# A change to a kernel

A Trainium2 kernel in raw Bass. Each change is traced through the code before it is run; then its result is given, and at the end why.

## The inputs

The reference program's inputs, by name, type and shape:

~~~text
L0_attn_x: float32 [16, 256, 128]
L0_attn_Wq: float32 [128, 128]
L0_attn_Wk: float32 [128, 128]
L0_attn_Wv: float32 [128, 128]
L0_attn_Wp: float32 [128, 128]
L0_attn_bp: float32 [128]
L0_attn_conv_w: float32 [128, 3]
L0_attn_conv_b: float32 [128]
L0_ffn_router_w: float32 [128, 8]
L0_ffn_router_b: float32 [8]
L0_ffn_gate_w: float32 [8, 128, 344]
L0_ffn_up_w: float32 [8, 128, 344]
L0_ffn_down_w: float32 [8, 344, 128]
L0_ffn_sh_gate_w: float32 [128, 344]
L0_ffn_sh_up_w: float32 [128, 344]
L0_ffn_sh_down_w: float32 [344, 128]
~~~

## The kernel

This version passes the check below. Parts that the changes do not touch are left out, as marked.

~~~python
from contextlib import ExitStack
import numpy as np
import concourse.bass as bass
from concourse import mybir
F32 = mybir.dt.float32
F32R = mybir.dt.float32r
I32 = mybir.dt.int32
ALU = mybir.AluOpType
ACT = mybir.ActivationFunctionType
AX = mybir.AxisListType
P = 128
NORM_VAR = 3
class Turn:
    def __init__(self, n, k, r, least):
        self.n, self.k, self.r, self.least = n, k, r, least
# ... lines 16 to 24 stand in the diff
                n = s - d
# ... lines 26 to 43 stand in the diff
    def link(self, ins):
        self.n = self.n + 1
        ins.then_inc(self.sem, 1)
        self.eng.wait_ge(self.sem, self.n)
def build(nc, x, wqT, wkvT, wpT, bp, conv_w, conv_b, router_w, router_b,
          gate_w, up_w, down_w, sh_gate_w, sh_up_w, sh_down_w, out, slots, pair_out):
    B, S, D = x.shape
    NT = B * S // P
    G = 4
    NG = NT // G
    GT = G * P
    BG = GT // S
    TB = S // P
    HEADS = 16
    HD = D // HEADS
    E, _, F = gate_w.shape
    FC = [P, P, F - 2 * P]
    NC = len(FC)
    TILES = NT * 2 + E
    REC = D + 4
    GU = 2 * F
    WCOLS = 2 * GU + NC * 2 * P
    TOK = NT * P
    EPS = 1e-5
    assert D == P and len(FC) == 3 and 0 < FC[2] <= P and TILES % 8 == 0
    with ExitStack() as ctx:
        def sb(name, shape, dt=F32):
            return ctx.enter_context(nc.sbuf_tensor(name, shape, dt))
        def sem(name):
            return ctx.enter_context(nc.semaphore(name))
        acc = sb("acc", [P, NT, D])
        rec = sb("rec", [P, NT, REC])
        xT = sb("xT", [P, NT * P])
        W = sb("W", [P, E + 1, WCOLS], F32R)
        stage = sb("stage", [P, 2, GU + NC * P])
        split = sb("split", [P, 8192], F32R)
        work = sb("work", [P, 8392])
        ident = sb("ident", [P, P])
        head_rows = sb("head_rows", [P, HEADS])
        head_block = sb("head_block", [P, HEADS, HD])
        before = sb("before", [P, P])
# ... lines 85 to 87 left out
        wp_sb = sb("wp_sb", [P, D])
# ... lines 89 to 95 left out
        same_expert = sb("same_expert", [P, E, NT])
        expert_id = sb("expert_id", [P, E])
        tile_expert = sb("tile_expert", [P, TILES], I32)
        slot_lo = sb("slot_lo", [P, NT], I32)
        slot_hi = sb("slot_hi", [P, NT], I32)
        tile_no = sb("tile_no", [P, TILES])
        mv = sb("mv", [P, NT, 2])
        small = sb("small", [P, 14, NT])
        cols = sb("cols", [P, 6, E])
        counts_i = sb("counts_i", [P, 2, E], I32)
        dest = sb("dest", [P, 8], I32)
        wslot = sb("wslot", [P, 8])
        meta = sb("meta", [P, 6, 4])
# ... lines 109 to 126 stand in the diff
                if len(shape) == 2:
                    return v.rearrange("p (a b) -> p a b", a=shape[0])
                return v
# ... lines 130 to 146 stand in the diff
        ex = take(NT, E)
        first = take(NT, E)
        second = take(NT, E)
# ... lines 150 to 158 stand in the diff
        silu_s = take(2, GT)
        h_s = take(2, GT)
        y_s = take(G, D)
        take = area(work)
        FP = NC * P
# ... lines 164 to 167 left out
        xs = stage[:, :, :].rearrange("p a b -> p (a b)")[:, 0:8 * REC].rearrange("p (t w) -> p t w", w=REC)
        take = area(split)
        xh_s = take(2, GT)
        xl_s = take(2, GT)
        hh_s = take(2 * NC, GT)
        hl_s = take(2 * NC, GT)
        take = area(split)
        xh_e = take(2, D)
# ... lines 176 to 178 left out
        def w_gu(e, part, which):
            a = part * GU + which * F
            return W[:, e, a:a + F]
# ... lines 182 to 187 stand in the diff
        masks_ready = sem("masks_ready")
        pad_ready = sem("pad_ready")
        slots_cleared = sem("slots_cleared")
# ... lines 191 to 197 stand in the diff
        bias_added = sem("bias_added")
        xT_mm = sem("xT_mm")
        xT_out = sem("xT_out")
# ... lines 201 to 208 left out
        routed = sem("routed")
        tiles_ready = sem("tiles_ready")
        spread = sem("spread")
        xr_in = [sem(f"xr_in{j}") for j in range(2)]
        q_mm = sem("q_mm")
        kv_mm = sem("kv_mm")
# ... lines 215 to 217 left out
        v_act = sem("v_act")
        q_ready = sem("q_ready")
        k_ready = sem("k_ready")
# ... lines 221 to 224 left out
        attn_ready = sem("attn_ready")
        atT_mm = sem("atT_mm")
        loc_act = sem("loc_act")
        conv_step = sem("conv_step")
        loc_ready = sem("loc_ready")
        at_ready = sem("at_ready")
        proj_mm = sem("proj_mm")
        proj_added = sem("proj_added")
# ... lines 233 to 236 left out
        sh_h = sem("sh_h")
        sh_hh = sem("sh_hh")
        sh_hl = sem("sh_hl")
        sh_y_mm = sem("sh_y_mm")
# ... lines 241 to 244 left out
        xs_in = [sem(f"xs_in{j}") for j in range(2)]
        ex_xT_mm = sem("ex_xT_mm")
        ex_xh = sem("ex_xh")
        ex_xl = sem("ex_xl")
        ex_gu_mm = sem("ex_gu_mm")
# ... lines 250 to 255 left out
        ex_y_act = sem("ex_y_act")
        meta_step = sem("meta_step")
        meta_ready = sem("meta_ready")
# ... lines 259 to 264 stand in the diff
        fin_ready = sem("fin_ready")
        stored = sem("stored")
        block = ctx.enter_context(nc.Block())
# ... lines 268 to 272 left out
        def _(sp):
            for g in range(NG):
                sp.dma_start(acc[:, G * g:G * g + G, :], x_rows[:, G * g:G * g + G, :]).then_inc(x_in[g], 16)
            def load_weights(gate, up, down, k):
                sp.dma_start(stage[:, k, 0:F], gate).then_inc(stage_in[k], 16)
                sp.dma_start(stage[:, k, F:GU], up).then_inc(stage_in[k], 16)
                d = stage[:, k, GU:].rearrange("p (c w) -> p c w", c=NC)
                sp.dma_start(d[:, 0:2, :], down[0:2 * P, :].rearrange("(c p) w -> p c w", p=P)).then_inc(stage_in[k], 16)
                sp.dma_start(d[0:FC[2], 2, :], down[2 * P:F, :]).then_inc(stage_in[k], 16)
            sp.wait_ge(stage_clear, 1)
            load_weights(sh_gate_w, sh_up_w, sh_down_w, 0)
            load_weights(gate_w[0], up_w[0], down_w[0], 1)
# ... lines 285 to 303 stand in the diff
                if t.past(2):
                    sp.wait_ge(ex_xT_mm, 4 * t.n - 4)
                    sp.sem_inc(sp_loads, 1)
                    sp.wait_ge(meta_ready, t.n - 1)
                    sp.sem_inc(sp_loads, 1)
                sp.dma_start(xs[:, 4 * t.k:4 * t.k + 4, :],
                             slot_rows[:, bass.ds(t.n * 4, 4), :]).then_inc(xs_in[t.k], 16)
            pipeline(sp, TILES // 4, 0, 2, xs_load)
            for j in range(4):
                sp.wait_ge(y_sent[j], 16 * TILES // 4)
            pair = pair_out.rearrange("(t p) d -> p t d", p=P)
            Q = NT // 4
            for j in range(4):
                sp.dma_start(xT[:, j * Q * P:(j + 1) * Q * P].rearrange("p (t d) -> p t d", d=D),
                             pair[:, j * Q:(j + 1) * Q, :]).then_inc(pair_in[j], 16)
                sp.dma_start(rec[:, j * Q:(j + 1) * Q, 0:D],
                             pair[:, NT + j * Q:NT + (j + 1) * Q, :]).then_inc(pair_in[j], 16)
            for j in range(4):
                sp.wait_ge(fin_ready, j + 1)
                sp.dma_start(out_rows[:, j * Q:(j + 1) * Q, :], acc[:, j * Q:(j + 1) * Q, :]).then_inc(stored, 16)
            sp.wait_ge(stored, 64)
        @block.gpsimd
        def _(pool):
            c = Chain(pool, pool_const)
            pool.memset(stage[:, :, GU + 2 * P:], 0.0).then_inc(stage_clear, 1)
            c.link(pool.memset(ident[:, :], 0.0))
            c.link(pool.affine_select(out=ident[:, :], in_=ident[:, :], compare_op=ALU.not_equal, fill=1.0,
                                      base=0, pattern=[[-1, P]], channel_multiplier=1))
# ... lines 332 to 337 left out
            c.link(pool.affine_select(out=head_rows[:, :], in_=head_rows[:, :], compare_op=ALU.is_ge, fill=0.0,
                                      base=0, pattern=[[-HD, HEADS]], channel_multiplier=1))
            c.link(pool.affine_select(out=head_rows[:, :], in_=head_rows[:, :], compare_op=ALU.is_ge, fill=0.0,
                                      base=HD - 1, pattern=[[HD, HEADS]], channel_multiplier=-1))
            pool.tensor_copy(head_block[:, :, :], head_rows[:, :].unsqueeze(2).to_broadcast([P, HEADS, HD]))
            c.link(pool.memset(before[:, :], 1.0))
            c.link(pool.affine_select(out=before[:, :], in_=before[:, :], compare_op=ALU.is_gt, fill=0.0,
                                      base=0, pattern=[[1, P]], channel_multiplier=-1))
# ... lines 346 to 348 left out
            pool.iota(expert_id[:, :], [[1, E]], base=0, channel_multiplier=0, **exact)
            pool.iota(tile_no[:, :], [[1, TILES]], base=0, channel_multiplier=0, **exact)
            pool.iota(slot_id[:, :], [[P, TILES]], base=0, channel_multiplier=1, **exact)
            pool.memset(vb[:, :, D:D + 1], 1.0)
# ... lines 353 to 363 stand in the diff
                               ALU.add).then_inc(bias_added, 1)
            pool.wait_ge(routed, 1)
            pool.wait_ge(slots_cleared, 16)
            for t in range(NT):
                for at in (slot_lo, slot_hi):
                    pool.indirect_dma_start(out=slots, out_offset=bass.IndirectOffsetOnAxis(ap=at[:, t:t + 1], axis=0),
                                            in_=rec[:, t, :], in_offset=None).then_inc(spread, 16)
            def send(turn):
                t = turn(0)
                pool.wait_ge(ex_y, t.n + 1)
                pool.sem_inc(sends, 1)
                pool.indirect_dma_start(out=pair_out,
                                        out_offset=bass.IndirectOffsetOnAxis(ap=dest[:, t.k:t.k + 1], axis=0),
                                        in_=y_buf[:, t.k % 4, :], in_offset=None).then_inc(y_sent[t.k % 4], 16)
            pipeline(pool, TILES, 0, 8, send)
        @block.tensor
        def _(pe):
            pe.wait_ge(masks_ready, 1)
            pe.wait_ge(consts_in, 16 * N_CONST)
            def norm_step(turn):
                if t := turn(0):
                    pe.wait_ge(xn_ready, t.n + 1)
                    if t.past(2):
                        pe.wait_ge(xT_out, t.n - 1)
                    for j in range(G):
                        m = nc.tensor.transpose(PS[:, t.k, j * P:(j + 1) * P], rec[:, t.n * G + j, 0:D], ident[:, :])
                    m.then_inc(xT_mm, 1)
                if t := turn(1):
                    pe.wait_ge(xT_out, t.n + 1)
                    if t.past(2):
                        pe.wait_ge(lg_out, t.n - 1)
                    nc.tensor.matmul(PS[0:E, 2 + t.k, :], router_sb[:, :], xT[:, bass.ds(t.n * GT, GT)],
                                     start=True, stop=True).then_inc(lg_mm, 1)
                if t := turn(2):
                    pe.wait_ge(lg_out, t.n + 1)
                    for j in range(G):
                        m = nc.tensor.matmul(PS[:, 4, bass.ds((t.n * G + j) * E, E)], lgT[:, t.k, j * P:(j + 1) * P],
                                             ident[0:E, 0:E], start=True, stop=True)
                    m.then_inc(logits_mm, 1)
            pipeline(pe, NG, 2, 2, norm_step, loop=False)
            def count_tokens():
                pe.wait_ge(chosen_ready, 1)
                m = chosen.rearrange("p t e -> p (t e)")
                nc.tensor.matmul(PS[:, 6, 0:NT * E], before[:, :], m, start=True, stop=True)
                nc.tensor.matmul(PS[:, 6, NT * E:2 * NT * E], ones[:, :], m, start=True, stop=True).then_inc(counts_mm, 1)
            def attention_step(turn):
# ... lines 410 to 428 stand in the diff
                    if t.past(1):
                        pe.wait_ge(kvm_ready, t.n)
                    for j in range(G):
                        b, i = j // TB, j % TB
                        m = nc.tensor.matmul(PS[:, 3, b * (D + 1):(b + 1) * (D + 1)], kb[:, t.k * G + j, :],
# ... lines 434 to 446 stand in the diff
                    if t.past(1):
                        pe.wait_ge(attn_ready, t.n)
                    for j in range(G):
                        w = D + HEADS
                        m = nc.tensor.matmul(PS[:, 4 + j // 2, (j % 2) * w:(j % 2 + 1) * w],
# ... lines 452 to 459 stand in the diff
                nc.tensor.matmul(out_ap, lh, rl, start=False, stop=False)
                return nc.tensor.matmul(out_ap, ll, rh, start=False, stop=True)
            def shared_step(turn):
                gu, y = turn(1), turn(2)
                for c in range(NC):
                    if gu:
                        par = (gu.k + c) % 2
                        if c == 0:
                            pe.wait_ge(sh_xl, gu.n + 1)
                        if gu.past(1) or c >= 2:
                            pe.wait_ge(sh_h, gu.n * NC + c - 1)
                        for which in range(2):
                            a = which * F + c * P
                            m = products(PS[0:FC[c], 2 * which + par, :],
# ... lines 474 to 480 stand in the diff
                        for j in range(G):
                            m = down(PS[:, 4 + 2 * y.k + j // 2, (j % 2) * 2 * P:(j % 2 + 1) * 2 * P], w_down(E),
                                     lambda c, h, j=j: (hh_s, hl_s)[h][0:FC[c], y.k * NC + c, j * P:(j + 1) * P])
                        m.then_inc(sh_y_mm, 1)
            def down(out_ap, wd, hidden):
                for c in range(NC):
                    nc.tensor.matmul(out_ap, hidden(c, 0), wd[0:FC[c], c, :], start=(c == 0), stop=False)
# ... lines 488 to 507 stand in the diff
                    p = t.k % 2
                    g, u = PS[:, p, 0:F], PS[:, 2 + p, 0:F]
                    nc.tensor.matmul(g, xh_e[:, p, :], w[:, 0:F], start=True, stop=False)
                    nc.tensor.matmul(g, xh_e[:, p, :], w[:, GU:GU + F], start=False, stop=False)
                    nc.tensor.matmul(u, xh_e[:, p, :], w[:, F:GU], start=True, stop=False)
# ... lines 513 to 518 stand in the diff
                        pe.wait_ge(ex_hl, t.n - 1)
                    p = t.k % 2
                    for c in range(NC):
# ... lines 522 to 528 stand in the diff
                    p = t.k % 2
                    down(PS[:, 7, 0:2 * P], wd,
                         lambda c, h, p=p: (hh_e, hl_e)[h][0:FC[c], p, c * P:(c + 1) * P]).then_inc(ex_y_mm, 1)
            pipeline(pe, TILES, 3, 8, expert_step)
        @block.scalar
        def _(act):
            for dst, src in ((wq_sb, wqT), (wkv_sb, wkvT), (wp_sb, wpT), (cw, conv_w), (router_sb, router_w)):
                act.dma_start(dst[:, :], src).then_inc(consts_in, 16)
# ... lines 537 to 548 stand in the diff
                if t := turn(0):
                    act.wait_ge(xT_mm, t.n + 1)
                    nc.scalar.copy(xT[:, bass.ds(t.n * GT, GT)], PS[:, t.k, :]).then_inc(xT_out, 1)
                if t := turn(1):
                    act.wait_ge(lg_mm, t.n + 1)
# ... lines 554 to 572 stand in the diff
                    if t.past(2):
# ... lines 574 to 594 stand in the diff
                    if t.past(2):
                        act.wait_ge(sh_gu_mm, NC * (t.n - 1))
                    nc.scalar.copy(xh_s[:, t.k, :], xT[:, bass.ds(t.n * GT, GT)]).then_inc(sh_xh, 1)
                gu, y = turn(1), turn(2)
                for c in range(NC):
                    if gu:
                        par, m = (gu.k + c) % 2, gu.n * NC + c
                        act.wait_ge(sh_gu_mm, m + 1)
# ... lines 603 to 632 stand in the diff
                    if t.past(2):
                        act.wait_ge(ex_y_mm, t.n - 1)
                    nc.scalar.copy(hh_e[:, p, :], PS[:, 4 + p, 0:FP]).then_inc(ex_hh, 1)
                if t := turn(3):
# ... lines 637 to 639 left out
                    if t.past(2):
# ... lines 641 to 643 left out
            pipeline(act, TILES, 3, 8, expert_step)
        @block.vector
        def _(dve):
            V = nc.vector
            for g in range(NG):
                dve.wait_ge(x_in[g], 16)
                for j in range(G):
                    m = V.bn_stats(stats[:, g * G + j, :], acc[:, g * G + j, :])
            c = Chain(dve, ln_step)
            c.link(m)
            for t in range(NT):
# ... lines 655 to 657 left out
            c.link(V.tensor_scalar(veps, mv[:, :, 1], EPS, None, ALU.add))
            assert c.n == NORM_VAR
# ... lines 660 to 663 left out
            c.link(V.tensor_scalar(t1, t2, -0.5, 1.5, ALU.mult, ALU.add))
            c.link(V.tensor_tensor(rstd, r, t1, ALU.mult))
            with dve.Fori(0, NG) as g:
                for j in range(G):
                    t = g * G + j
                    m = V.tensor_scalar(rec[:, bass.ds(t, 1), 0:D], acc[:, bass.ds(t, 1), :],
                                        mv[:, bass.ds(t, 1), 0], rstd[:, bass.ds(t, 1)], ALU.subtract, ALU.mult)
                m.then_inc(xn_ready, 1)
            c = Chain(dve, rt_step)
            def by_token(v):
                return v.unsqueeze(2).to_broadcast([P, NT, E])
            def by_expert(v):
                return v.unsqueeze(1).to_broadcast([P, NT, E])
# ... lines 677 to 679 left out
            dve.wait_ge(logits_mm, NG)
            c.link(V.tensor_tensor(L, PS[:, 4, 0:NT * E].rearrange("p (t e) -> p t e", e=E), by_expert(rbias[:, :]), ALU.add))
            c.link(V.tensor_reduce(m1, L, AX.X, ALU.max))
            V.tensor_tensor(ex, L, by_token(m1), ALU.subtract).then_inc(shifted, 1)
            def largest(values, m, i, mask):
                c.link(V.tensor_tensor(tmp, values, by_token(m), ALU.is_equal))
                c.link(V.tensor_scalar(tmp, tmp, -float(E), float(E), ALU.mult, ALU.add))
                c.link(V.tensor_tensor(tmp, tmp, by_expert(expert_id[:, :]), ALU.add))
# ... lines 688 to 693 left out
            V.tensor_tensor(chosen, first, second, ALU.add).then_inc(chosen_ready, 1)
# ... lines 695 to 698 left out
            for mask, p in ((first, p1), (second, p2)):
                c.link(V.tensor_tensor(tmp, ex, mask, ALU.mult))
                c.link(V.tensor_reduce(p, tmp, AX.X, ALU.add))
            c.link(V.scalar_tensor_tensor(t1, p1, 1e-20, p2, ALU.add, ALU.add))
# ... lines 703 to 709 left out
            c.link(V.tensor_tensor(rec[:, :, D + 2], p1, p2, ALU.add))
            c.link(V.tensor_tensor(p1, w1, t2, ALU.mult))
            c.link(V.tensor_tensor(p2, w2, t1, ALU.mult))
            c.link(V.tensor_tensor(rec[:, :, D + 3], p1, p2, ALU.add))
            dve.wait_ge(counts_mm, 1)
            c.link(V.tensor_copy(totals, PS[:, 6, NT * E:2 * NT * E].rearrange("p (t e) -> p e t", e=E)))
            flat = "p e t -> p (e t)"
            c.link(V.tensor_tensor_scan(upto.rearrange(flat), same_expert[:, :, :].rearrange(flat),
                                        totals.rearrange(flat), 0.0, ALU.mult, ALU.add))
            n_tiles, ends, base = cols[:, 0, :], cols[:, 1, :], cols[:, 2, :]
            c.link(V.tensor_scalar(counts_i[:, 0, :], upto[:, :, NT - 1], float(P - 1), None, ALU.add))
# ... lines 721 to 723 left out
            c.link(V.tensor_tensor_scan(ends, ones[:, 0:E], n_tiles, 0.0, ALU.mult, ALU.add))
            c.link(V.tensor_tensor(base, ends, n_tiles, ALU.subtract))
            c.link(V.tensor_scalar(base, base, float(P), None, ALU.mult))
            c.link(V.tensor_tensor(upto, upto, totals, ALU.subtract))
            c.link(V.tensor_tensor(upto, upto, base.unsqueeze(2).to_broadcast([P, E, NT]), ALU.add))
            c.link(V.tensor_tensor(pos, PS[:, 6, 0:NT * E].rearrange("p (t e) -> p t e", e=E),
                                   upto.rearrange("p e t -> p t e"), ALU.add))
            c.link(V.tensor_tensor(pos, pos, chosen, ALU.mult))
            c.link(V.tensor_reduce(hi, pos, AX.X, ALU.max))
            c.link(V.tensor_reduce(lo, pos, AX.X, ALU.add))
            c.link(V.tensor_tensor(lo, lo, hi, ALU.subtract))
            V.tensor_copy(rec[:, :, D + 1], hi)
            V.tensor_copy(slot_hi[:, :], hi)
            V.tensor_copy(slot_lo[:, :], lo).then_inc(routed, 1)
            at, nxt = L2.rearrange("p t e -> p (t e)")[:, 0:TILES], L.rearrange("p t e -> p (t e)")[:, 0:TILES]
            c.link(V.tensor_scalar(at, tile_no[:, :], ends[:, 0:1], None, ALU.is_ge))
            for e in range(1, E - 1):
                c.link(V.scalar_tensor_tensor(nxt, tile_no[:, :], ends[:, e:e + 1], at, ALU.is_ge, ALU.add))
                at, nxt = nxt, at
            V.tensor_copy(tile_expert[:, :], at).then_inc(tiles_ready, 1)
            dve.wait_ge(tiles_ready, 1)
            dve.wait_ge(bias_added, 1)
            num_psum = [PS[:, 4 + b, 0:2 * (D + HEADS)].rearrange("p (t w) -> p t w", t=2) for b in range(2)]
            seq = "p (b s) -> p b s"
            def attention_step(turn):
                if t := turn(1):
                    dve.wait_ge(loc_act, t.n + 1)
                    l3 = loc[:, t.k, :].rearrange(seq, s=S)
                    x3 = xT[:, bass.ds(t.n * GT, GT)].rearrange(seq, s=S)
                    V.scalar_tensor_tensor(l3[:, :, 1:S], x3[:, :, 0:S - 1], cw[:, 0:1], l3[:, :, 1:S],
                                           ALU.mult, ALU.add).then_inc(conv_step, 1)
# ... lines 755 to 769 stand in the diff
                        dve.wait_ge(num_mm, t.n - 1)
                    st = PS[:, 3, 0:BG * (D + 1)].rearrange("p (b w) -> p b w", b=BG)
                    km = kvm[:, t.k * BG:(t.k + 1) * BG, :]
                    V.tensor_tensor(km[:, :, 0:D], st[:, :, 0:D], head_block[:, :, :].rearrange("p h d -> p (h d)")
                                    .unsqueeze(1).to_broadcast([P, BG, D]), ALU.mult)
# ... lines 775 to 787 stand in the diff
                        m = V.tensor_scalar(den[:, 2 * b:2 * b + 2, :], num_psum[b][:, :, D:D + HEADS], 1e-6, None, ALU.max)
                    m.then_inc(num_step, 1)
                    dve.wait_ge(num_step, 2 * t.n + 1)
                    V.reciprocal(rden, den).then_inc(num_step, 1)
                    dve.wait_ge(num_step, 2 * t.n + 2)
                    if t.past(1):
                        dve.wait_ge(atT_mm, t.n)
                    for b in range(2):
                        m = V.tensor_tensor(attn[:, 2 * b:2 * b + 2, :].rearrange("p t (h d) -> p t h d", d=HD),
                                            num_psum[b][:, :, 0:D].rearrange("p t (h d) -> p t h d", d=HD),
# ... lines 798 to 810 stand in the diff
                        dve.wait_ge(sh_silu, m + 1)
# ... lines 812 to 828 stand in the diff
            def slot_data(t):
                dve.wait_ge(xs_in[t.k // 4], 16 * (t.r + 1))
                n0 = (2 * t.r + t.k // 4) * LINKS
                c = Chain(dve, meta_step, n0)
                is_hi, not_hi, a, b, is_pad, d = (meta[:, i, :] for i in range(6))
                m4 = xs[:, t.k:t.k + 4, :]
                token, high, wl, wh = (m4[:, :, D + i] for i in range(4))
                ids = slot_id[:, bass.ds(t.n, 4)]
                c.link(V.tensor_tensor(is_hi, high, ids, ALU.is_equal))
                c.link(V.tensor_tensor(not_hi, high, ids, ALU.not_equal))
                c.link(V.tensor_tensor(a, is_hi, wh, ALU.mult))
                c.link(V.tensor_tensor(b, not_hi, wl, ALU.mult))
                c.link(V.tensor_tensor(wslot[:, t.k:t.k + 4], a, b, ALU.add))
                c.link(V.scalar_tensor_tensor(d, is_hi, float(TOK), token, ALU.mult, ALU.add))
                c.link(V.tensor_scalar(is_pad, high, 0.0, None, ALU.is_lt))
                c.link(V.tensor_tensor(is_pad, is_pad, ids, ALU.mult))
                V.tensor_tensor(dest[:, t.k:t.k + 4], d, is_pad, ALU.add).then_inc(meta_ready, 1)
            def expert_step(turn):
                if t := turn(0):
                    dve.wait_ge(ex_xh, t.n + 1)
                    p = t.k % 2
                    V.tensor_tensor(xl_e[:, p, :], PS[:, 6, 0:P], xh_e[:, p, :].bitcast(F32),
                                    ALU.subtract).then_inc(ex_xl, 1)
                if t := turn(1):
                    p = t.k % 2
                    dve.wait_ge(ex_silu, t.n + 1)
                    if t.past(2):
                        dve.wait_ge(ex_hT_mm, t.n - 1)
                    V.tensor_tensor(h_e[:, p, 0:F], PS[:, 2 + p, 0:F], silu_e[:, p, :], ALU.mult).then_inc(ex_h, 1)
                if t := turn(2):
                    p = t.k % 2
                    dve.wait_ge(ex_hh, t.n + 1)
                    V.tensor_tensor(hl_e[:, p, :], PS[:, 4 + p, 0:FP], hh_e[:, p, :].bitcast(F32),
                                    ALU.subtract).then_inc(ex_hl, 1)
                if t := turn(3):
# ... lines 864 to 867 left out
                    if t.past(4):
                        dve.wait_ge(y_sent[t.k % 4], 16 * (2 * t.r + t.k // 4))
                    V.scalar_tensor_tensor(y_buf[:, t.k % 4, :], PS[:, 7, 0:P],
                                           wslot[:, t.k:t.k + 1], y_half[:, p, :], ALU.mult, ALU.add).then_inc(ex_y, 1)
            pipeline(dve, TILES, 3, 8, expert_step)
            Q = NT // 4
            for j in range(4):
                dve.wait_ge(pair_in[j], 32)
                a = acc[:, j * Q:(j + 1) * Q, :]
                V.tensor_tensor(a, a, xT[:, j * Q * P:(j + 1) * Q * P].rearrange("p (t d) -> p t d", d=D),
                                ALU.add).then_inc(fin_step, 1)
                dve.wait_ge(fin_step, j + 1)
                V.tensor_tensor(a, a, rec[:, j * Q:(j + 1) * Q, 0:D], ALU.add).then_inc(fin_ready, 1)
# ... lines 881 to 891 left out
        return nc.dram_tensor(name, a.shape, mybir.dt.from_np(a.dtype), kind="ExternalInput").ap()
# ... lines 893 to 905 left out
~~~

## The check

Each version is built for the chip and then run in the instruction-level simulator with its race detector on. The run must end, and the outputs must be finite and agree with the reference within bounds. A version can fail by a data race, a semaphore race, a deadlock, NaN or inf, wrong values, a read of memory that it has not written, or a refusal by the build. The simulator fills memory that was never written with NaN and refuses most reads of bytes that still belong to an earlier tile.

## Change 1, to the kernel above

~~~diff
--- before.py
+++ after.py
@@ -16,9 +16,9 @@
     def past(self, depth):
         if isinstance(self.n, int):
             return self.n >= depth
-        assert self.least >= depth - 1
+        assert self.least >= depth
         return True
-def pipeline(eng, total, lag, ring, step, between=None, loop=True):
+def pipeline(eng, total, lag, ring, step, between=None, loop=True, peeled=1):
     def at(s, r, k, least):
         def turn(d):
             if isinstance(s, int):
@@ -26,18 +26,16 @@
                 return Turn(n, n % ring, n // ring, n) if 0 <= n < total else None
             return Turn(s - d, (k - d) % ring, r + (k - d) // ring, least - d)
         return turn
-    for s in range(ring if loop else total):
-        step(at(s, 0, s, s))
+    for s in range(peeled * ring if loop else total):
+        step(at(s, 0, s % ring, s))
         if between and s == 0:
             between()
     if loop:
-        rounds(eng, total, ring, step, at)
+        with eng.Fori(peeled, total // ring) as r:
+            for k in range(ring):
+                step(at(r * ring + k, r, k, peeled * ring + k))
     for s in range(total, total + lag):
-        step(at(s, 0, 0, s))
-def rounds(eng, total, ring, step, at):
-    with eng.Fori(1, total // ring) as r:
-        for k in range(ring):
-            step(at(r * ring + k, r, k, ring + k))
+        step(at(s, 0, s % ring, s))
 class Chain:
     def __init__(self, eng, sem, start=0):
         self.eng, self.sem, self.n = eng, sem, start
@@ -109,18 +107,6 @@
         def area(base):
             at = [0]
             def take(*shape):
-                n = 1
-                for d in shape:
-                    n *= d
-                v = base[:, at[0]:at[0] + n]
-                at[0] += n
-                if len(shape) == 2:
-                    return v.rearrange("p (a b) -> p a b", a=shape[0])
-                return v
-            return take
-        def area(base):
-            at = [0]
-            def take(*shape):
                 n = int(np.prod(shape))
                 v = base[:, at[0]:at[0] + n]
                 at[0] += n
@@ -130,17 +116,15 @@
             return take
         take = area(work)
         xr = take(2, GT)
-        relu_q = take(GT)
-        relu_k = take(GT)
         qT = take(2, GT)
         kb = take(2 * G, D)
         vb = take(2 * G, D + 1)
+        loc = take(2, GT)
+        routing_at = 4 * 2 * GT + 2 * G * (D + 1)
         den = take(G, HEADS)
         rden = take(G, HEADS)
-        routing_at = 4 * 2 * GT + 2 * G * (D + 1) + 2 * G * HEADS
         kvm = take(2 * BG, D + HEADS)
         attn = take(G, D)
-        loc = take(2, GT)
         atT = take(2, GT)
         take = area(work[:, routing_at:])
         L = take(NT, E)
@@ -150,9 +134,9 @@
         chosen = take(NT, E)
         L2 = take(NT, E)
         tmp = take(NT, E)
-        totals = take(E, NT)
         upto = take(E, NT)
-        pos = take(NT, E)
+        pos = first
+        totals = second.rearrange("p t e -> p (t e)").rearrange("p (e t) -> p e t", e=E)
         stats = work[:, routing_at:routing_at + NT * 6].rearrange("p (t s) -> p t s", s=6)
         lgT = qT[0:E, :, :]
         take = area(work)
@@ -182,6 +166,7 @@
         def w_down(e):
             return W[:, e, 2 * GU:WCOLS].rearrange("p (c w) -> p c w", c=NC)
         PS = ctx.enter_context(nc.psum_tensor("PS", [P, 8, 512], F32))
+        kv_psum = PS[:, 1:3, :].rearrange("p b (t w) -> p (b t) w", w=2 * D)
         consts_in = sem("consts_in")
         x_in = [sem(f"x_in{j}") for j in range(NG)]
         pool_const = sem("pool_const")
@@ -191,7 +176,7 @@
         stage_in = [sem(f"stage_in{j}") for j in range(2)]
         stage_clear = sem("stage_clear")
         w_high = sem("w_high")
-        w_low = sem("w_low")
+        w_split = sem("w_split")
         ln_step = sem("ln_step")
         std_ready = sem("std_ready")
         xn_ready = sem("xn_ready")
@@ -259,6 +244,7 @@
         ex_y = sem("ex_y")
         sends = sem("sends")
         sp_loads = sem("sp_loads")
+        act_holds = sem("act_holds")
         y_sent = [sem(f"y_sent{j}") for j in range(4)]
         pair_in = [sem(f"pair_in{j}") for j in range(4)]
         fin_step = sem("fin_step")
@@ -285,19 +271,9 @@
             sp.wait_ge(pad_ready, 1)
             sp.dma_start(slot_rows, pad[:, :].unsqueeze(1).to_broadcast([P, TILES, REC])).then_inc(slots_cleared, 16)
             for e in range(1, E):
-                sp.wait_ge(w_high, e)
-                sp.wait_ge(w_low, e)
+                sp.wait_ge(w_split, e)
                 load_weights(gate_w[e], up_w[e], down_w[e], (e + 1) % 2)
-            def xr_load(turn):
-                t = turn(0)
-                sp.wait_ge(xT_out, t.n + 1)
-                sp.sem_inc(sp_loads, 1)
-                if t.past(2):
-                    sp.wait_ge(kv_mm, t.n - 1)
-                    sp.sem_inc(sp_loads, 1)
-                sp.dma_start(xr[:, t.k, :], xT[:, bass.ds(t.n * GT, GT)]).then_inc(xr_in[t.k], 16)
-            sp.wait_ge(w_low, E + 1)
-            pipeline(sp, NG, 0, 2, xr_load)
+            sp.wait_ge(w_split, E + 1)
             sp.wait_ge(spread, 16 * 2 * NT)
             def xs_load(turn):
                 t = turn(0)
@@ -353,11 +329,13 @@
             pool.iota(rec[:, :, D], [[P, NT]], base=0, channel_multiplier=1, **exact).then_inc(masks_ready, 1)
             for n in range(E + 1):
                 k, e = n % 2, (n - 1) % (E + 1)
+                pool.wait_ge(stage_in[k], 64 * (n // 2 + 1))
+                d, d_in = w_down(e), stage[:, k, GU:].rearrange("p (c w) -> p c w", c=NC)
+                pool.tensor_copy(W[:, e, 0:GU], stage[:, k, 0:GU])
+                pool.tensor_copy(d[:, :, 0:P], d_in).then_inc(w_high, 1)
                 pool.wait_ge(w_high, n + 1)
                 pool.tensor_tensor(W[:, e, GU:2 * GU], stage[:, k, 0:GU], W[:, e, 0:GU].bitcast(F32), ALU.subtract)
-                d = w_down(e)
-                pool.tensor_tensor(d[:, :, P:2 * P], stage[:, k, GU:].rearrange("p (c w) -> p c w", c=NC),
-                                   d[:, :, 0:P].bitcast(F32), ALU.subtract).then_inc(w_low, 1)
+                pool.tensor_tensor(d[:, :, P:2 * P], d_in, d[:, :, 0:P].bitcast(F32), ALU.subtract).then_inc(w_split, 1)
             pool.wait_ge(consts_in, 16 * N_CONST)
             pool.wait_ge(xn_ready, NG)
             pool.tensor_tensor(acc[:, :, :], acc[:, :, :], bpb[:, :].unsqueeze(1).to_broadcast([P, NT, D]),
@@ -410,19 +388,14 @@
                 if t := turn(0):
                     pe.wait_ge(xr_in[t.k], 16 * (t.r + 1))
                     if t.past(1):
-                        pe.wait_ge(v_act, t.n)
+                        pe.wait_ge(q_ready, t.n)
                     nc.tensor.matmul(PS[:, 0, :], wq_sb[:, :], xr[:, t.k, :], start=True, stop=True).then_inc(q_mm, 1)
+                    if t.past(1):
+                        pe.wait_ge(k_ready, t.n)
                     for j in range(G):
                         m = nc.tensor.matmul(PS[:, 1 + j // 2, (j % 2) * 2 * D:(j % 2 + 1) * 2 * D],
                                              xr[:, t.k, j * P:(j + 1) * P], wkv_sb[:, :], start=True, stop=True)
                     m.then_inc(kv_mm, 1)
-                if t := turn(2):
-                    pe.wait_ge(attn_ready, t.n + 1)
-                    if t.past(1):
-                        pe.wait_ge(at_ready, t.n)
-                    for j in range(G):
-                        m = nc.tensor.transpose(PS[:, 6, j * P:(j + 1) * P], attn[:, j, :], ident[:, :])
-                    m.then_inc(atT_mm, 1)
                 if t := turn(1):
                     pe.wait_ge(k_ready, t.n + 1)
                     pe.wait_ge(v_act, t.n + 1)
@@ -434,13 +407,12 @@
                                              vb[:, t.k * G + j, :], start=(i == 0), stop=(i == TB - 1))
                     m.then_inc(state_mm, 1)
                 if t := turn(2):
-                    pe.wait_ge(at_ready, t.n + 1)
+                    pe.wait_ge(attn_ready, t.n + 1)
                     if t.past(1):
-                        pe.wait_ge(proj_added, t.n)
+                        pe.wait_ge(at_ready, t.n)
                     for j in range(G):
-                        m = nc.tensor.matmul(PS[:, 7, j * D:(j + 1) * D], atT[:, t.k, j * P:(j + 1) * P], wp_sb[:, :],
-                                             start=True, stop=True)
-                    m.then_inc(proj_mm, 1)
+                        m = nc.tensor.transpose(PS[:, 6, j * P:(j + 1) * P], attn[:, j, :], ident[:, :])
+                    m.then_inc(atT_mm, 1)
                 if t := turn(1):
                     pe.wait_ge(kvm_ready, t.n + 1)
                     pe.wait_ge(q_ready, t.n + 1)
@@ -452,8 +424,16 @@
                                              qT[:, t.k, j * P:(j + 1) * P], kvm[:, t.k * BG + j // TB, :],
                                              start=True, stop=True)
                     m.then_inc(num_mm, 1)
-            pipeline(pe, NG, 2, 2, attention_step, between=count_tokens)
-            pe.wait_ge(w_low, E + 1)
+                if t := turn(2):
+                    pe.wait_ge(at_ready, t.n + 1)
+                    if t.past(1):
+                        pe.wait_ge(proj_added, t.n)
+                    for j in range(G):
+                        m = nc.tensor.matmul(PS[:, 7, j * D:(j + 1) * D], atT[:, t.k, j * P:(j + 1) * P], wp_sb[:, :],
+                                             start=True, stop=True)
+                    m.then_inc(proj_mm, 1)
+            pipeline(pe, NG, 2, 2, attention_step, between=count_tokens, peeled=2)
+            pe.wait_ge(w_split, E + 1)
             def products(out_ap, left, right):
                 (lh, ll), (rh, rl) = left, right
                 nc.tensor.matmul(out_ap, lh, rh, start=True, stop=False)
@@ -474,7 +454,7 @@
                                          (W[:, E, a:a + FC[c]], W[:, E, GU + a:GU + a + FC[c]]),
                                          (xh_s[:, gu.k, :], xl_s[:, gu.k, :]))
                         m.then_inc(sh_gu_mm, 1)
-                    if c == 0 and y:
+                    if c == 1 and y:
                         pe.wait_ge(sh_hl, y.n * NC + NC)
                         if y.past(1):
                             pe.wait_ge(sh_added, y.n)
@@ -488,20 +468,21 @@
                     m = nc.tensor.matmul(out_ap[:, 0:D], hidden(c, 1), wd[0:FC[c], c, 0:P],
                                          start=False, stop=(c == NC - 1))
                 return m
-            pipeline(pe, NG, 2, 2, shared_step)
+            pipeline(pe, NG, 2, 2, shared_step, peeled=2)
             pe.wait_ge(tiles_ready, 1)
             pe.wait_ge(h_clear, 1)
-            def expert_of(t):
-                return bass.ds(pe.value_load(tile_expert[0:1, bass.ds(t.n, 1)], min_val=0, max_val=E - 1), 1)
+            def experts_of(first):
+                return list(nc.values_load_multi_w_load_instructions(
+                    tile_expert[0:1, bass.ds(first, 4)], engines=(mybir.EngineType.PE,), min_val=0, max_val=E - 1,
+                    skip_runtime_bounds_check_because="a count of seven comparisons")[1])
+            known = {}
             def expert_step(turn):
-                if t := turn(0):
-                    pe.wait_ge(xs_in[t.k // 4], 16 * (t.r + 1))
-                    if t.past(1):
-                        pe.wait_ge(ex_xl, t.n)
-                    nc.tensor.transpose(PS[:, 6, 0:P], xs[:, t.k, 0:D],
-                                        ident[:, :]).then_inc(ex_xT_mm, 1)
-                if t := turn(1):
-                    w = W[:, expert_of(t), 0:2 * GU].rearrange("p e w -> p (e w)")
+                if t := turn(1):
+                    if t.k == 7:
+                        known.update(enumerate(experts_of(t.n - 3), 4))
+                    if t.k % 4 == 0:
+                        known.update(enumerate(experts_of(t.n), t.k))
+                    w = W[:, bass.ds(known[t.k], 1), 0:2 * GU].rearrange("p e w -> p (e w)")
                     pe.wait_ge(ex_xl, t.n + 1)
                     if t.past(2):
                         pe.wait_ge(ex_h, t.n - 1)
@@ -513,6 +494,12 @@
                     nc.tensor.matmul(u, xh_e[:, p, :], w[:, GU + F:2 * GU], start=False, stop=False)
                     nc.tensor.matmul(g, xl_e[:, p, :], w[:, 0:F], start=False, stop=True)
                     nc.tensor.matmul(u, xl_e[:, p, :], w[:, F:GU], start=False, stop=True).then_inc(ex_gu_mm, 1)
+                if t := turn(0):
+                    pe.wait_ge(xs_in[t.k // 4], 16 * (t.r + 1))
+                    if t.past(1):
+                        pe.wait_ge(ex_xl, t.n)
+                    nc.tensor.transpose(PS[:, 6, 0:P], xs[:, t.k, 0:D],
+                                        ident[:, :]).then_inc(ex_xT_mm, 1)
                 if t := turn(2):
                     pe.wait_ge(ex_h, t.n + 1)
                     if t.past(2):
@@ -522,7 +509,7 @@
                         m = nc.tensor.transpose(PS[:, 4 + p, c * P:(c + 1) * P], h_e[:, p, c * P:(c + 1) * P], ident[:, :])
                     m.then_inc(ex_hT_mm, 1)
                 if t := turn(3):
-                    wd = W[:, expert_of(t), 2 * GU:WCOLS].rearrange("p e (c w) -> p (e c) w", c=NC)
+                    wd = W[:, bass.ds(known[t.k], 1), 2 * GU:WCOLS].rearrange("p e (c w) -> p (e c) w", c=NC)
                     pe.wait_ge(ex_hl, t.n + 1)
                     if t.past(1):
                         pe.wait_ge(ex_y, t.n)
@@ -537,12 +524,6 @@
             act.dma_start(cb[:, :], conv_b.unsqueeze(1)).then_inc(consts_in, 16)
             act.dma_start(rbias[:, :], router_b.partition_broadcast(P)).then_inc(consts_in, 16)
             act.dma_start(bpb[:, :], bp.partition_broadcast(P)).then_inc(consts_in, 16)
-            for n in range(E + 1):
-                k, e = n % 2, (n - 1) % (E + 1)
-                act.wait_ge(stage_in[k], 64 * (n // 2 + 1))
-                nc.scalar.copy(W[:, e, 0:GU], stage[:, k, 0:GU])
-                nc.scalar.copy(w_down(e)[:, :, 0:P],
-                               stage[:, k, GU:].rearrange("p (c w) -> p c w", c=NC)).then_inc(w_high, 1)
             act.wait_ge(ln_step, NORM_VAR)
             nc.scalar.activation(small[:, 1, :], small[:, 0, :], ACT.Sqrt).then_inc(std_ready, 1)
             def norm_step(turn):
@@ -554,19 +535,15 @@
                     if t.past(2):
                         act.wait_ge(logits_mm, t.n - 1)
                     nc.scalar.copy(lgT[:, t.k, :], PS[0:E, 2 + t.k, :]).then_inc(lg_out, 1)
-            pipeline(act, NG, 1, 2, norm_step)
+            pipeline(act, NG, 1, 2, norm_step, peeled=2)
             act.wait_ge(shifted, 1)
             nc.scalar.activation(ex, ex, ACT.Exp).then_inc(exp_ready, 1)
-            kv_psum = PS[:, 1:3, :].rearrange("p b (t w) -> p (b t) w", w=2 * D)
             def attention_step(turn):
-                if t := turn(0):
+                if t := turn(1):
                     act.wait_ge(q_mm, t.n + 1)
                     if t.past(2):
                         act.wait_ge(num_mm, t.n - 1)
                     nc.scalar.activation(qT[:, t.k, :], PS[:, 0, :], ACT.Relu, scale=-1.0).then_inc(act_step, 1)
-                    if t.past(1):
-                        act.wait_ge(q_ready, t.n)
-                    nc.scalar.activation(relu_q, PS[:, 0, :], ACT.Relu)
                     act.wait_ge(act_step, 2 * t.n + 1)
                     nc.scalar.activation(qT[:, t.k, :], qT[:, t.k, :], ACT.Exp, scale=-1.0).then_inc(q_act, 1)
                     act.wait_ge(kv_mm, t.n + 1)
@@ -574,21 +551,21 @@
                         act.wait_ge(state_mm, t.n - 1)
                     kk = kb[:, t.k * G:(t.k + 1) * G, :]
                     nc.scalar.activation(kk, kv_psum[:, :, 0:D], ACT.Relu, scale=-1.0).then_inc(act_step, 1)
-                    if t.past(1):
-                        act.wait_ge(k_ready, t.n)
-                    nc.scalar.activation(relu_k.rearrange("p (t d) -> p t d", d=D), kv_psum[:, :, 0:D], ACT.Relu)
+                    nc.scalar.copy(vb[:, t.k * G:(t.k + 1) * G, 0:D], kv_psum[:, :, D:2 * D]).then_inc(v_act, 1)
                     act.wait_ge(act_step, 2 * t.n + 2)
                     nc.scalar.activation(kk, kk, ACT.Exp, scale=-1.0).then_inc(k_act, 1)
-                    nc.scalar.copy(vb[:, t.k * G:(t.k + 1) * G, 0:D], kv_psum[:, :, D:2 * D]).then_inc(v_act, 1)
-                if t := turn(1):
-                    act.wait_ge(routed, 1)
+                if t := turn(0):
+                    act.dma_start(xr[:, t.k, :], xT[:, bass.ds(t.n * GT, GT)]).then_inc(xr_in[t.k], 16)
+                if t := turn(1):
                     if t.past(2):
                         act.wait_ge(at_ready, t.n - 1)
+                        act.sem_inc(act_holds, 1)
                     nc.scalar.activation(loc[:, t.k, :], xT[:, bass.ds(t.n * GT, GT)], ACT.Identity,
                                          bias=cb[:, 0:1], scale=cw[:, 1:2]).then_inc(loc_act, 1)
-            pipeline(act, NG, 1, 2, attention_step)
+            act.wait_ge(xT_out, NG)
+            pipeline(act, NG, 1, 2, attention_step, peeled=2)
             act.wait_ge(proj_mm, NG)
-            act.wait_ge(w_low, E + 1)
+            act.wait_ge(w_split, E + 1)
             y_psum = [PS[:, 4 + 2 * k:6 + 2 * k, :].rearrange("p b (t w) -> p (b t) w", w=2 * P) for k in range(2)]
             def shared_step(turn):
                 if t := turn(0):
@@ -603,30 +580,33 @@
                         if gu.past(1) or c >= 2:
                             act.wait_ge(sh_h, m - 1)
                         nc.scalar.activation(silu_s[0:FC[c], par, :], PS[0:FC[c], par, :], ACT.Silu).then_inc(sh_silu, 1)
-                        act.wait_ge(sh_h, m + 1)
-                        if gu.past(2):
-                            act.wait_ge(sh_y_mm, gu.n - 1)
-                        nc.scalar.copy(hh_s[0:FC[c], gu.k * NC + c, :], h_s[0:FC[c], par, :]).then_inc(sh_hh, 1)
-                    if c == 0 and y:
+                    high = (gu, c - 1) if c else (y, NC - 1)
+                    if high[0]:
+                        t, c1 = high
+                        act.wait_ge(sh_h, t.n * NC + c1 + 1)
+                        if t.past(2):
+                            act.wait_ge(sh_y_mm, t.n - 1)
+                        nc.scalar.copy(hh_s[0:FC[c1], t.k * NC + c1, :], h_s[0:FC[c1], (t.k + c1) % 2, :]).then_inc(sh_hh, 1)
+                    if c == 1 and y:
                         act.wait_ge(sh_y_mm, y.n + 1)
                         if y.past(1):
                             act.wait_ge(sh_added, y.n)
                         nc.scalar.copy(y_s, y_psum[y.k][:, :, P:2 * P]).then_inc(sh_y_act, 1)
-            pipeline(act, NG, 2, 2, shared_step)
+            pipeline(act, NG, 2, 2, shared_step, peeled=3)
             act.wait_ge(sh_added, NG)
             def expert_step(turn):
-                if t := turn(0):
-                    act.wait_ge(ex_xT_mm, t.n + 1)
-                    if t.past(2):
-                        act.wait_ge(ex_gu_mm, t.n - 1)
-                    p = t.k % 2
-                    nc.scalar.copy(xh_e[:, p, :], PS[:, 6, 0:P]).then_inc(ex_xh, 1)
                 if t := turn(1):
                     p = t.k % 2
                     act.wait_ge(ex_gu_mm, t.n + 1)
                     if t.past(2):
                         act.wait_ge(ex_h, t.n - 1)
                     nc.scalar.activation(silu_e[:, p, :], PS[:, p, 0:F], ACT.Silu).then_inc(ex_silu, 1)
+                if t := turn(0):
+                    act.wait_ge(ex_xT_mm, t.n + 1)
+                    if t.past(2):
+                        act.wait_ge(ex_gu_mm, t.n - 1)
+                    p = t.k % 2
+                    nc.scalar.copy(xh_e[:, p, :], PS[:, 6, 0:P]).then_inc(ex_xh, 1)
                 if t := turn(2):
                     p = t.k % 2
                     act.wait_ge(ex_hT_mm, t.n + 1)
@@ -755,15 +735,10 @@
                     dve.wait_ge(conv_step, t.n + 1)
                     V.scalar_tensor_tensor(l3[:, :, 0:S - 1], x3[:, :, 1:S], cw[:, 2:3], l3[:, :, 0:S - 1],
                                            ALU.mult, ALU.add).then_inc(loc_ready, 1)
-                if t := turn(2):
-                    dve.wait_ge(atT_mm, t.n + 1)
-                    dve.wait_ge(loc_ready, t.n + 1)
-                    if t.past(1):
-                        dve.wait_ge(proj_mm, t.n)
-                    V.tensor_tensor(atT[:, t.k, :], PS[:, 6, :], loc[:, t.k, :], ALU.add).then_inc(at_ready, 1)
                 if t := turn(0):
                     dve.wait_ge(q_act, t.n + 1)
-                    V.tensor_tensor(qT[:, t.k, :], qT[:, t.k, :], relu_q, ALU.add).then_inc(q_ready, 1)
+                    V.scalar_tensor_tensor(qT[:, t.k, :], PS[:, 0, :], 0.0, qT[:, t.k, :],
+                                           ALU.max, ALU.add).then_inc(q_ready, 1)
                 if t := turn(1):
                     dve.wait_ge(state_mm, t.n + 1)
                     if t.past(2):
@@ -775,13 +750,15 @@
                     V.tensor_tensor(km[:, :, D:D + HEADS], st[:, :, D:D + 1].to_broadcast([P, BG, HEADS]),
                                     head_rows[:, :].unsqueeze(1).to_broadcast([P, BG, HEADS]), ALU.mult).then_inc(kvm_ready, 1)
                 if t := turn(2):
-                    dve.wait_ge(proj_mm, t.n + 1)
-                    a = acc[:, bass.ds(t.n * G, G), :].rearrange("p t d -> p (t d)")
-                    V.tensor_tensor(a, PS[:, 7, :], a, ALU.add).then_inc(proj_added, 1)
+                    dve.wait_ge(atT_mm, t.n + 1)
+                    dve.wait_ge(loc_ready, t.n + 1)
+                    if t.past(2):
+                        dve.wait_ge(proj_mm, t.n - 1)
+                    V.tensor_tensor(atT[:, t.k, :], PS[:, 6, :], loc[:, t.k, :], ALU.add).then_inc(at_ready, 1)
                 if t := turn(0):
                     dve.wait_ge(k_act, t.n + 1)
-                    kk = kb[:, t.k * G:(t.k + 1) * G, :].rearrange("p t d -> p (t d)")
-                    V.tensor_tensor(kk, kk, relu_k, ALU.add).then_inc(k_ready, 1)
+                    kk = kb[:, t.k * G:(t.k + 1) * G, :]
+                    V.scalar_tensor_tensor(kk, kv_psum[:, :, 0:D], 0.0, kk, ALU.max, ALU.add).then_inc(k_ready, 1)
                 if t := turn(1):
                     dve.wait_ge(num_mm, t.n + 1)
                     for b in range(2):
@@ -798,13 +775,17 @@
                                             rden[:, 2 * b:2 * b + 2, :].unsqueeze(3).to_broadcast([P, 2, HEADS, HD]),
                                             ALU.mult)
                     m.then_inc(attn_ready, 1)
-            pipeline(dve, NG, 2, 2, attention_step)
+                if t := turn(2):
+                    dve.wait_ge(proj_mm, t.n + 1)
+                    a = acc[:, bass.ds(t.n * G, G), :].rearrange("p t d -> p (t d)")
+                    V.tensor_tensor(a, PS[:, 7, :], a, ALU.add).then_inc(proj_added, 1)
+            pipeline(dve, NG, 2, 2, attention_step, peeled=2)
             def shared_step(turn):
+                gu, y = turn(1), turn(2)
                 if t := turn(0):
                     dve.wait_ge(sh_xh, t.n + 1)
                     V.tensor_tensor(xl_s[:, t.k, :], xT[:, bass.ds(t.n * GT, GT)], xh_s[:, t.k, :].bitcast(F32),
                                     ALU.subtract).then_inc(sh_xl, 1)
-                gu, y = turn(1), turn(2)
                 for c in range(NC):
                     if gu:
                         par, m, f = (gu.k + c) % 2, gu.n * NC + c, FC[c]
@@ -812,17 +793,20 @@
                         if gu.past(1) or c >= 2:
                             dve.wait_ge(sh_hl, m - 1)
                         V.tensor_tensor(h_s[0:f, par, :], PS[0:f, 2 + par, :], silu_s[0:f, par, :], ALU.mult).then_inc(sh_h, 1)
-                        dve.wait_ge(sh_hh, m + 1)
-                        V.tensor_tensor(hl_s[0:f, gu.k * NC + c, :], h_s[0:f, par, :],
-                                        hh_s[0:f, gu.k * NC + c, :].bitcast(F32), ALU.subtract).then_inc(sh_hl, 1)
-                    if c == 0 and y:
+                    low = (gu, c - 1) if c else (y, NC - 1)
+                    if low[0]:
+                        t, c1 = low
+                        dve.wait_ge(sh_hh, t.n * NC + c1 + 1)
+                        V.tensor_tensor(hl_s[0:FC[c1], t.k * NC + c1, :], h_s[0:FC[c1], (t.k + c1) % 2, :],
+                                        hh_s[0:FC[c1], t.k * NC + c1, :].bitcast(F32), ALU.subtract).then_inc(sh_hl, 1)
+                    if c == 1 and y:
                         dve.wait_ge(sh_y_act, y.n + 1)
                         a = acc[:, bass.ds(y.n * G, G), :]
                         V.tensor_tensor(a, PS[:, 4 + 2 * y.k:6 + 2 * y.k, :].rearrange("p b (t w) -> p (b t) w", w=2 * P)[:, :, 0:P],
                                         a, ALU.add).then_inc(sh_step, 1)
                         dve.wait_ge(sh_step, y.n + 1)
                         V.tensor_tensor(a, a, y_s, ALU.add).then_inc(sh_added, 1)
-            pipeline(dve, NG, 2, 2, shared_step)
+            pipeline(dve, NG, 2, 2, shared_step, peeled=2)
             dve.wait_ge(sh_added, NG)
             V.memset(h_e[:, :, F:FP], 0.0).then_inc(h_clear, 1)
             LINKS = 8
~~~

### Trace

1. Hunks in order.
   - `past` asserts `least >= depth`. `pipeline` gains `peeled`, and `rounds` is inlined.
   - A duplicate `area` goes. `relu_q` and `relu_k` go, `loc` moves, `routing_at` shrinks, `pos` aliases `first` and `totals` aliases `second`.
   - `kv_psum` moves up, `w_low` becomes `w_split`, and `act_holds` is new.
   - SP loses the `xr` load. Pool takes over the high-part copies of `W`.
   - PE: attention waits and order, shared `y` at `c == 1`, expert ids by fours, and expert turn(1) before turn(0).
   - ACT: no weight copies, the `xr` DMA, turn(1) work in attention, and delayed `hh_s`.
   - DVE: fused max/add from PSUM, new attention order, and delayed `hl_s`.

2. Does any loop fail the stricter assert? In the loop `least` is `peeled*ring + k - d`. Expert turn(3) has at least 8-3=5 against `past(4)`. `xs_load` has 2 against 2. DVE attention turn(2) has 4-2=2 against `past(2)`. ACT shared turn(2) has 6-2=4 against 2. All hold.

3. Does `peeled=3` overrun the total? The 512 columns of bank 6 hold `2 * NT * E`. With E=8 ("seven comparisons"), NT=32 fits, so NG=8 and `Fori(3, 4)` runs one trip after six peeled steps. The sizes agree with NT=32, while NG=4 would make the peel senseless.

4. Work layout, with BG=2 as the old total implies: 5256+576+512+1024+1024=8392 words, the declared width. New: `xr` 1024, `qT` 1024, `kb` 1024, `vb` 1032, `loc` 1024 end at 5128, which is `routing_at` = 4096+1032. Then den/rden 128, kvm 576, attn 512 and atT 1024 reach 7368. Routing takes 8*256=2048 and reaches 7176. Both fit.

5. Is `first` or `second` still needed when overwritten? Their printed readers are `chosen` and the `p1`/`p2` products. `totals` is written after `dve.wait_ge(counts_mm, 1)`, which follows PE's wait on `chosen_ready`, and the products are linked in the chain. `pos` comes later. Closed.

6. ACT drops `wait_ge(routed, 1)` before `loc`. `loc` now lies at words 4104 to 5128, below the routing area, so no routing value is hit.

7. Weights: n=0 gives e=8 in stage 0. Pool waits `stage_in[0]` at 64, copies, then waits `w_high` at 1 before subtracting. The first copy has no increment of its own, but the elementwise work keeps each core on its own partitions and a core takes the next instruction after its own share, as the Trainium skill's GPSIMD Engine Reference describes. Completion of the second copy on all cores therefore covers the first. SP reloads stage 0 after `w_split` at 1, and n=2 then waits for 128. The last value is 9, which PE, ACT and SP await. Operands are SBUF only and F32R was already a Pool output dtype; the skill does not say how the copy rounds.

8. `xr` DMA on ACT: `act.wait_ge(xT_out, NG)` precedes all loads. At s=2 the load n=2 overwrites slot 0. ACT's turn(1), n=1, has waited `kv_mm` at 2, so PE's reads of n=0 are finished. At s=7 `kv_mm` at 7 covers the reader n=5. The consumer waits `xr_in[k]` at 16*(r+1), and the earlier DMA on that semaphore was already awaited by PE before its `kv_mm`. Closed.

9. PSUM in attention: can ACT and DVE meet in banks 0 to 2? ACT reads bank 0, waits `act_step` and sends `q_act`; only then does DVE read bank 0. ACT issues relu and the `vb` copy from banks 1 and 2, then `Exp` with `k_act`; DVE reads after `k_act`. Does `k_act` cover the `vb` copy? The Trainium skill's PSUM page calls the ScalarE queue strict FIFO, so the later `Exp` completes behind it. PE rewrites bank 0 after `q_ready` and banks 1 and 2 after `k_ready`. Each `scalar_tensor_tensor` has one PSUM input, which is legal.

10. Attention deadlock, at step s. PE turn(0) needs `xr_in` from ACT step s and `q_ready`, `k_ready` at s from DVE step s-1. ACT step s needs `kv_mm` at s from PE step s-1 and, for `loc`, `at_ready` at s-2 from DVE step s-1. DVE's q at s needs ACT step s+1, which needs PE's turn(0) of s. DVE `kvm` needs PE state of s; `atT` needs PE's transpose, whose `attn_ready` at s-1 came a step earlier; num needs `kvm` and q already sent; proj needs `at_ready` sent before. No cycle. At s=0 ACT only loads, then s=1 processes n=0. Count matmuls sit after PE step 0, and DVE reaches them through `exp_ready`, which ACT sends before attention.

11. `atT` now waits `proj_mm` at n-1: slot n%2 was last read by projection n-2. Correct. `attn` still waits `atT_mm` at n.

12. Shared, step with gu=g: DVE h at m=3g needs `sh_hl` at 3g-1; the previous step's c=2 did item 3g-2, giving 3g-1. Then the delayed item 3g-1 is split after ACT's `hh_s`. PE at c=1 waits `sh_hl` at 3g, now reached. ACT's `y` copy follows `sh_y_mm` at g. For h slots, item m overwrites m-2, covered by `sh_hl >= m-1`, which implies `sh_hh`. Drain s=9: gu is None, `(y, 2)` supplies item 23, and `y` is finished at c=1. Order holds.

13. Expert ids: s=1 loads known 0..3 and s=5 loads 4..7. At loop trip k=0, turn(1) has t.k=7 and n=8r-1, so `experts_of(8r-4)` refreshes 4..7 before turn(3) uses 5, 6, 7 at k=0..2. k=1 reloads 0..3, first used by turn(3) at k=3. k=5 reloads 4..7, used at k=7. Drain s=72 reads 68..71, inside 72, and serves n=69..71. No stale id.

14. Expert order: PE gu of n=s-1 needs `ex_xl` at s from DVE step s-1. ACT silu needs that gu, then ACT copies bank 6 after the transpose of s. DVE follows with `xl_e`, then h. No mutual wait. First PSUM reuse is held by `h_clear`, sent after `sh_added` reaches NG.

15. No fault stands. The riskiest new access is the ACT-issued overwrite of `xr`, closed by `act.wait_ge(kv_mm, t.n + 1)` in the preceding turn(1). Remaining doubt lies with the multi-load helper and Pool's F32R copy, which the printed lines do not settle. The forecast is a pass.

Verdict before the run: it passes the check (chance of passing: 80 in 100).

### Result

The version passed the check.

## Why change 1 passed

A near version failed with a data race:

~~~text
RaceCondition: Single-core race (core 0)
WRITE(stage) without proper synchronization with prior op READ(stage) which is Pool instruction #61, but this WRITE is only synchronized with Pool instructions through #60. The current op is SDMA packets on HWDGE queue of SP (qSPDynamicHW) engines 0,1,2,3,4,5,6,7,8,9,10,11,12,13,14,15 (#45 on engine 0).
Prior Instruction I-257 :  PL TensorTensor wait:S[w_high]>=9 out=[dt.float32r@W_set+15696:[[19296, 128], [1, 688]]] in=[dt.float32@stage_set:[[2144, 128], [1, 688]], dt.float32@W_set+15008:[[19296, 128], [1, 688]]] op=AluOpType.subtract 
[cut]
~~~

From that version to this one:

~~~diff
--- before.py
+++ after.py
@@ -274,4 +274,5 @@
                 sp.wait_ge(w_split, e)
                 load_weights(gate_w[e], up_w[e], down_w[e], (e + 1) % 2)
+            sp.wait_ge(w_split, E + 1)
             sp.wait_ge(spread, 16 * 2 * NT)
             def xs_load(turn):
~~~

The easiest break is the reuse of `stage`. `xs` is the first `8*REC` = 1056 words of `stage`, all inside the 1072-word half k=0. Pool's last weight trip, n=8, also reads that half: its first subtract reads words 0 to 688 and its second words 688 to 1072. The first `xs` load writes words 0 to 528 and must follow the first subtract; the second load writes words 528 to 1056 and must follow both. The change deletes `sp.wait_ge(w_low, E + 1)` with the `xr` load but puts `sp.wait_ge(w_split, E + 1)` in its place.

`w_split` reaches 9 when the second n=8 subtract ends. The first carries no increment. The Trainium skill's GPSIMD page says a core starts the next instruction only after its own share, and both subtracts span the same partitions.

The near version lacks only that SP line. Its message names `WRITE(stage)` by SP's queue against Pool #61, the TensorTensor with `wait:S[w_high]>=9` reading 688 words of `stage`. SP was ordered only through #60, likely the n=8 high-part copy that Pool awaits. The remaining `sp.wait_ge(spread, 16 * 2 * NT)` did not help: Pool issues those DMAs after the subtracts, but nothing on Pool awaits `w_split`. The deciding rule, that later issue is not completion, comes from the message and agrees with that page.

The trace in hindsight. The forecast was right. Step 7 decided it in part: it counted `w_split` to 9 and said that "PE, ACT and SP await" it. It never joined `xs` to `stage`, so the need for SP's wait stayed unstated, and step 15 ranked the `xr` overwrite as riskiest instead.



Step 3 inferred NT=32 from bank size; the message's row of 19296 words over 2144 confirms E+1 = 9. Step 5 leaned on left-out lines for `first` and `second`, and step 10 on the unseen `exp_ready` wait. The pass settles the multi-load helper and Pool's F32R copy for build and simulator; on a chip neither was run.

To carry over. When a change removes a load that sat behind a wait, check which later DMA overwrites a buffer under another name, here `xs` over `stage`. Confirm that the wait counts the last reader's completion, since a semaphore raised by DMAs which that engine issued later did not cover it.
